# A change to a kernel

A Trainium2 kernel in raw Bass. Each change is traced through the code before it is run; then its result is given, and at the end why.

## The inputs

From the reference program:

~~~python
kernel_name = 'mk_adaln_d1_jaxref_r8_b32f40'
~~~

The reference program's inputs, by name, type and shape:

~~~text
L0_attn_u: float32 [4, 512, 128]
L0_attn_w_in: float32 [384, 128]
L0_attn_b_in: float32 [384]
L0_attn_conv_w: float32 [384, 3]
L0_attn_conv_b: float32 [384]
L0_attn_w1: float32 [64, 33]
L0_attn_b1: float32 [64]
L0_attn_w2: float32 [256, 64]
L0_attn_b2: float32 [256]
L0_attn_filt_bias: float32 [2, 128]
L0_attn_filt_decay: float32 [2, 128]
L0_attn_w_out: float32 [128, 128]
L0_attn_b_out: float32 [128]
L0_ffn_gate_weight: float32 [32, 128]
L0_ffn_e_score_correction_bias: float32 [32]
L0_ffn_experts_gate_up: float32 [32, 128, 128]
L0_ffn_experts_down: float32 [32, 128, 64]
L0_ffn_shared_gate_w: float32 [128, 128]
L0_ffn_shared_up_w: float32 [128, 128]
L0_ffn_shared_down_w: float32 [128, 128]
L0_c: float32 [4, 128]
L0_wmod: float32 [128, 768]
~~~

## The kernel

This version passes the check below. Parts that the changes do not touch are left out, as marked.

~~~python
from contextlib import ExitStack
import concourse.bass as bass
import numpy as np
from concourse import mybir
F32 = mybir.dt.float32
F32R = mybir.dt.float32r
U32 = mybir.dt.uint32
I32 = mybir.dt.int32
ALU = mybir.AluOpType
ACT = mybir.ActivationFunctionType
AX_X = mybir.AxisListType.X
P = 128
B, L, D = 4, 512, 128
NJ = L // P
NT = B * NJ
NK = NJ // 2
LH = L // 2
HB = B // 2
HW = HB * D
STEPS = 4
SLOTS = 3
ORDER = 2
GROUPS = ORDER + 1
EMB, HID = 33, 64
E, TOP_K, N_GROUP, TOPK_GROUP = 32, 6, 8, 4
GS = E // N_GROUP
ROUTED_SCALE = 2.5
INTER = 64
PAIRS = E // 2
NU = PAIRS + 1
EPS = 1e-5
MAX8 = 8
BIG = 3.0e38
FREQ = 10.0
ROUND = 1.5 * 2.0 ** 23
ROOT_BITS = float(0x5F3759DF)
TWO_PI = (6.28125, 1.9340515136718750e-03, 1.2556659146298881e-06)
PI = 3.1415925
USLOTS = 3
HSLOTS = 5
WSLOTS = 4
LAG = 3
SCALE_AT = ((0, 1), (0, 2), (0, 3))
NORMED_AT = ((0, 4), (0, 5), (0, 6), (0, 7))
TURNED_AT = ((0, 6), (0, 9))
SCALED_AT = ((0, 6), (0, 9))
LOGITS_AT = ((0, 8), (0, 11))
LOGITS_COPIED_AT = ((0, 8), (0, 11))
ROUTE_AT = ((0, 6), (1, 1), (1, 8))
WEIGHTS_TURNED_AT = ((0, 13), (1, 7), (1, 14))
WEIGHTS_COPIED_AT = ((0, 13), (1, 7), (1, 14))
LATE_CHUNK_AT = (0, 2)
EARLY_CHUNKS = 2
CHUNK = 2
def build(nc, io, out):
    ctx = ExitStack()
    with ctx:
        def sem(name):
            return ctx.enter_context(nc.semaphore(name))
        def sb(name, shape, dt=F32):
            return ctx.enter_context(nc.sbuf_tensor(name, shape, dt))
        def overlay(region, *groups):
            got, most = {}, 0
            for group in groups:
                with ExitStack() as inner:
                    words = 0
                    for name, shape, dt in group:
                        got[name] = inner.enter_context(nc.sbuf_tensor(name, shape, dt))
                        words += int(np.prod(shape[1:]))
                    most = max(most, words)
            sb(region, [P, most + 16])
            return got
        GATE_BANKS, UP_BANKS = (0, 1, 4), (2, 3, 5)
        FILTER_ODD, FILTER_EVEN = (7, 3), (6, 2)
        STEP_ODD, STEP_EVEN = (4, 2), (5, 3)
        bank = [ctx.enter_context(nc.psum_tensor(f"bank{i}", [P, 512], F32)) for i in range(8)]
        x = sb("x", [P, B, NJ, D])
        fwd_hi = sb("fwd_hi", [P, 2, NK, 2, LH], F32R)
        fwd_lo = sb("fwd_lo", [P, 2, NK, 2, LH], F32R)
        inv_hi = sb("inv_hi", [P, 2, NK, 2, LH], F32R)
        inv_lo = sb("inv_lo", [P, 2, NK, 2, LH], F32R)
        SETUP_WORDS = 2 * NJ * ORDER * D + B * L
        weights = overlay(
            "region_weights",
            [("w_hi", [P, NU, 3, D], F32R), ("w_lo", [P, NU, 3, D], F32R)],
            [("not_used", [P, 2 * NU * 3 * D - SETUP_WORDS], F32), ("h_hi", [P, NJ, ORDER * D], F32R),
             ("h_lo", [P, NJ, ORDER * D], F32R), ("h_t", [P, B, L], F32)],
        )
        w_hi, w_lo, h_hi, h_lo, h_t = (weights[k] for k in ("w_hi", "w_lo", "h_hi", "h_lo", "h_t"))
        v = sb("v", [P, B, L])
        tok_hi = sb("tok_hi", [P, NJ, B, D], F32R)
        tok_lo = sb("tok_lo", [P, NJ, B, D], F32R)
        w_stage = sb("w_stage", [P, 2, CHUNK, 3, D])
        ident = sb("ident", [P, P])
        w_in_t = sb("w_in_t", [P, GROUPS * D])
        w_out_t = sb("w_out_t", [P, D])
        w_out_g = sb("w_out_g", [P, B, D])
        gate_w_t = sb("gate_w_t", [P, E])
        cols = sb("cols", [P, 15])
        tap_bias = sb("tap_bias", [P, 3, GROUPS])
        conv_bias = sb("conv_bias", [P, 3, GROUPS])
        consts = sb("consts", [P, 16])
        rows = sb("rows", [P, 672])
        modT = sb("modT", [P, 6, B])
        stats = sb("stats", [P, NT, 6])
        mv = sb("mv", [P, NT, 2])
        var_eps = sb("var_eps", [P, NT])
        bias_col = sb("bias_col", [P, NT])
        rstd = sb("rstd", [P, NT])
        newton = sb("newton", [P, NT])
        c_t = sb("c_t", [P, B])
        silu_c = sb("silu_c", [P, B])
        sign = sb("sign", [P, B])
        big = overlay(
            "region_spectra",
            [("decay", [P, NJ, ORDER * D], F32),
             ("wmod", [P, 6 * D], F32)],
            [("y_hi", [P, SLOTS, 2, 2 * HW], F32R), ("y_lo", [P, SLOTS, 2, 2 * HW], F32R), ("gap", [P, 16], F32),
             ("odd", [P, 2 * HW], F32), ("folded", [P, 2, 2 * HW], F32)],
            [("silu_g", [P, USLOTS, L], F32), ("act", [P, USLOTS, L], F32),
             ("act_hi", [P, HSLOTS, L], F32R), ("act_lo", [P, HSLOTS, L], F32R), ("moe_t", [P, L], F32)],
        )
        mid = overlay(
            "region_gates",
            [("gates", [P, ORDER, B, L], F32)],
            [("xhat", [P, NT, D], F32), ("comb_t", [E, NT * P], F32)],
        )
        gates, xhat, comb_t = (mid[k] for k in ("gates", "xhat", "comb_t"))
        small = overlay(
            "region_products",
            [("silu_rep", [P, B, P], F32), ("ga", [P, B, D], F32),
             ("ga_sign", [P, B, D], F32), ("turns", [HID, L], F32), ("angle", [HID, L], F32)],
            [("y", [P, NK, 2, 2 * HW], F32), ("cross", [P, 2, 2 * HW], F32), ("even_odd", [P, 2, 2 * HW], F32)],
            [("scores", [P, NT, E], F32), ("biased", [P, NT, E], F32), ("group_max", [P, NT, N_GROUP + TOPK_GROUP], F32),
             ("group_left", [P, NT, N_GROUP + TOPK_GROUP], F32), ("group_in", [P, NT, N_GROUP], F32),
             ("masked", [P, NT, E + 2], F32), ("left", [P, NT, E + 2], F32), ("top8", [P, NT, MAX8], F32),
             ("weight_sum", [P, NT], F32), ("comb", [P, NT, E], F32)],
        )
        filt = overlay(
            "region_filter",
            [("pos_t", [EMB + 1, L], F32), ("w1a", [EMB + 1, HID], F32), ("w2a", [HID + 1, ORDER * D], F32),
             ("wave", [HID + 1, L], F32)],
            [("filt_c", [P, ORDER, NJ, D], F32), ("filt_s", [P, ORDER, NJ, D], F32)],
            [("pair_weights", [P, WSLOTS, L], F32)],
        )
        filt_c, filt_s, pair_weights = filt["filt_c"], filt["filt_s"], filt["pair_weights"]
        decay, wmod, y_hi, y_lo, odd, folded = (
            big[k] for k in ( "decay", "wmod", "y_hi", "y_lo", "odd", "folded"))
        silu_g, act, act_hi, act_lo = (big[k] for k in ("silu_g", "act", "act_hi", "act_lo"))
        moe_t = big["moe_t"]
        silu_rep, ga, ga_sign, turns, angle = (
            small[k] for k in ("silu_rep", "ga", "ga_sign", "turns", "angle"))
        y, cross, even_odd = small["y"], small["cross"], small["even_odd"]
        scores, biased, group_max, group_left, group_in = (
            small[k] for k in ("scores", "biased", "group_max", "group_left", "group_in"))
        masked, left, top8, weight_sum, comb = (small[k] for k in ("masked", "left", "top8", "weight_sum", "comb"))
        pos_t, w1a, w2a, wave = (filt[k] for k in ("pos_t", "w1a", "w2a", "wave"))
        h_time = decay
        x_tiles = x[:].rearrange("p b j d -> p (b j) d")
        h2 = v
        h2_hi = tok_hi[:].rearrange("p j b d -> p (j b d)").rearrange("p (b l) -> p b l", b=B)
        h2_lo = tok_lo[:].rearrange("p j b d -> p (j b d)").rearrange("p (b l) -> p b l", b=B)
        SA, CA, GA, SB, CB, GB = range(6)
        DECAY, FBIAS, BOUT, CORR = slice(0, 256), slice(256, 512), slice(512, 640), slice(640, 672)
        mod_in, filt_in, const_in, proj_in, late_in = (
            sem(n) for n in ("mod_in", "filt_in", "const_in", "proj_in", "late_in"))
        pair_in = [sem(f"pair_in{i}") for i in range(WSLOTS)]
        x_in = [sem(f"x_in{b}") for b in range(B)]
        c_in, dft_in, inv_in, conv_bias_done = sem("c_in"), sem("dft_in"), sem("inv_in"), sem("conv_bias_done")
        n_chunks = -(-NU // CHUNK)
        w_in_sem = [sem(f"w_in{i}") for i in range(2)]
        silu_c_done, rep_done, mod_mm, ga_mm, ga_copied, mod_done, ga_done, zero_done = (
            sem(n) for n in ("silu_c_done", "rep_done", "mod_mm", "ga_mm", "ga_copied", "mod_done", "ga_done", "zero_done"))
        rstd_done, xhat_done, xhat_t, h_t_done = (
            sem(n) for n in ("rstd_done", "xhat_done", "xhat_t", "h_t_done"))
        proj_mm, mid_done, gates_done, v_done = (
            sem(n) for n in ("proj_mm", "mid_done", "gates_done", "v_done"))
        z_mm, angle_in, angle_done, wave_done, decay_done, h_mm, h_done, h_hi_done, h_lo_done, filt_done = (
            sem(n) for n in ("z_mm", "angle_in", "angle_done", "wave_done", "decay_done", "h_mm", "h_done",
                             "h_hi_done", "h_lo_done", "filt_done"))
        w_hi_done, w_lo_done = sem("w_hi_done"), sem("w_lo_done")
        v_t, tok_hi_done, tok_lo_done, odd_mm, even_mm, odd_copied, folded_done, prod_done = (
            sem(n) for n in ("v_t", "tok_hi_done", "tok_lo_done", "odd_mm", "even_mm", "odd_copied", "folded_done",
                             "prod_done"))
        y_done, even_odd_done, y_hi_done, y_lo_done, inv_mm, residual_done = (
            sem(n) for n in ("y_done", "even_odd_done", "y_hi_done", "y_lo_done", "inv_mm", "residual_done"))
        logits_copied, tables_done = sem("logits_copied"), sem("tables_done")
        attn_mm, x1_done, h2_done, h2_hi_done, h2_lo_done, logits_mm, scores_done, comb_done, comb_tr, comb_t_done = (
            sem(n) for n in ("attn_mm", "x1_done", "h2_done", "h2_hi_done", "h2_lo_done", "logits_mm", "scores_done",
                             "comb_done", "comb_tr", "comb_t_done"))
        gate_mm, up_mm, down_mm, silu_done, gated_done, act_done, act_hi_done, act_lo_done = (
            sem(n) for n in ("gate_mm", "up_mm", "down_mm", "silu_done", "gated_done", "act_done",
                             "act_hi_done", "act_lo_done"))
        moe_done, moe_tr, out_done, stored = (sem(n) for n in ("moe_done", "moe_tr", "out_done", "stored"))
        dve_chain, act_chain, pool_chain = sem("dve_chain"), sem("act_chain"), sem("pool_chain")
        block = ctx.enter_context(nc.Block())
        def chunk_units(q):
            return q * CHUNK, min(NU, (q + 1) * CHUNK)
        def unit(b, u):
            return NU * b + u + 1
        def before(u):
            return u - USLOTS if u >= USLOTS else max(r for r in range(NU) if r % USLOTS == u % USLOTS) - NU
        def half_slot(u):
            return HSLOTS - 1 if u == PAIRS else u % (HSLOTS - 1)
        def half_before(u):
            return max(r for r in range(-NU, u) if half_slot(r % NU) == half_slot(u))
        def conv_place(m):
            return (GROUPS - 1, m) if m < B else ((m - B) // B, m % B)
        def conv_out(m):
            return v[:, m] if m < B else gates[:, (m - B) // B, m % B]
        def conv_bank(m):
            return bank[2 + m if m < B else m % 2 if m in step_projections(1) else 6 + m % 2]
        def step_projections(s):
            return (B + 2 * s, B + 2 * s + 1)
        def step_batches(s):
            return range(HB * (s % 2), HB * (s % 2) + HB)
        def slot(s, kt):
            return (NK * s + kt) % SLOTS
        def slot_reader(s, kt):
            q = NK * s + kt - SLOTS
            return q // NK if q >= 0 else None
        @block.sync
        def _(sp):
            def load_x(b):
                sp.dma_start(x[:, b], io["x"][b].rearrange("(j p) d -> p j d", p=P)).then_inc(x_in[b], 16)
            sp.dma_start(c_t[:], io["c_t"]).then_inc(c_in, 16)
            load_x(0)
            sp.dma_start(wmod[:], io["wmod"]).then_inc(mod_in, 16)
            load_x(1)
            sp.dma_start(w1a[:], io["w1a"]).then_inc(filt_in, 16)
            sp.dma_start(pos_t[:], io["pos_t"]).then_inc(filt_in, 16)
            load_x(2)
            load_x(3)
            sp.dma_start(cols[:], io["cols"]).then_inc(proj_in, 16)
            sp.dma_start(ident[:], io["ident"]).then_inc(proj_in, 16)
            sp.dma_start(w_in_t[:], io["w_in_t"]).then_inc(proj_in, 16)
            sp.dma_start(w_out_t[:], io["w_out_t"]).then_inc(proj_in, 16)
            sp.dma_start(w2a[:], io["w2a"]).then_inc(filt_in, 16)
            sp.dma_start(rows[:], io["rows"].rearrange("(a n) -> a n", a=1).to_broadcast([P, 672])).then_inc(const_in, 16)
            sp.dma_start(consts[:], io["consts"]).then_inc(const_in, 16)
            sp.dma_start(gate_w_t[:], io["gate_w_t"]).then_inc(late_in, 16)
            def load_weights(q):
                a, z = chunk_units(q)
                if q >= 2:
                    sp.wait_ge(w_lo_done, q - 1)
                sp.dma_start(w_stage[:, q % 2, 0:z - a], io["w_experts"][:, a:z]).then_inc(w_in_sem[q % 2], 16)
            for q in range(n_chunks - 1):
                load_weights(q)
            sp.wait_ge(prod_done, NK * STEPS)
            def store(b):
                sp.wait_ge(out_done, b)
                sp.dma_start(out[bass.ds(b - 1, 1)].rearrange("o (j p) d -> p (o j) d", p=P),
                             x[:, bass.ds(b - 1, 1)].rearrange("p o j d -> p (o j) d")).then_inc(stored, 16)
# ... lines 254 to 276 left out
        def _(pool):
            chain = [0]
            def link(ins):
                chain[0] += 1
                ins.then_inc(pool_chain, 1)
                pool.wait_ge(pool_chain, chain[0])
# ... lines 283 to 304 left out
            def split_weights(q):
                a, z = chunk_units(q)
                pool.wait_ge(w_hi_done, q + 1)
                if z * 3 * D > NU * 3 * D - SETUP_WORDS:
                    pool.wait_ge(proj_mm, GROUPS * B)
                te.tensor_tensor(w_lo[:, a:z], w_stage[:, q % 2, 0:z - a], w_hi[:, a:z].bitcast(F32),
                                 ALU.subtract).then_inc(w_lo_done, 1)
            def split_h2(b):
                pool.wait_ge(h2_hi_done, b + 1)
                te.tensor_tensor(h2_lo[:, b], h2[:, b], h2_hi[:, b].bitcast(F32),
                                 ALU.subtract).then_inc(h2_lo_done, 1)
# ... lines 316 to 341 left out
            def experts(b):
                for u in range(NU):
                    pool.wait_ge(act_hi_done, unit(b, u))
                    nc.gpsimd.tensor_tensor(act_lo[:, half_slot(u)], act[:, u % USLOTS], act_hi[:, half_slot(u)].bitcast(F32),
                                            ALU.subtract).then_inc(act_lo_done, 1)
                    if isinstance(b, int) and (b, u) == LATE_CHUNK_AT:
                        split_weights(n_chunks - 1)
                    if isinstance(b, int) and (b, u) in SCALED_AT:
                        split_h2(HB + SCALED_AT.index((b, u)))
            experts(0)
            with pool.Fori(1, B) as b:
                experts(b)
        @block.scalar
        def _(act_e):
# ... lines 356 to 375 left out
            def project(m):
                g, _ = conv_place(m)
                act_e.wait_ge(proj_mm, m + 1)
                for i, cut in enumerate((slice(0, 1), slice(1, L - 1), slice(L - 1, L))):
                    last = sc.activation(conv_out(m)[:, cut], conv_bank(m)[:, cut], ACT.Identity,
                                         bias=conv_bias[:, i, g:g + 1], scale=cols[:, 6 + g:7 + g])
                last.then_inc(mid_done, 1)
# ... lines 383 to 387 left out
            def split_weights(q):
                a, z = chunk_units(q)
                act_e.wait_ge(w_in_sem[q % 2], 16 * (q // 2 + 1))
                sc.activation(w_hi[:, a:z], w_stage[:, q % 2, 0:z - a], ACT.Copy).then_inc(w_hi_done, 1)
            def copy_odd(q, bank_odd):
                act_e.wait_ge(odd_mm, q + 1)
                if q:
                    act_e.wait_ge(folded_done, 2 * q)
                sc.activation(odd[:], bank_odd[:], ACT.Copy).then_inc(odd_copied, 1)
            def split_tokens(s, b):
                act_e.wait_ge(v_t, HB * s + b % HB + 1)
                sc.activation(tok_hi[:, :, b], bank[b % 2][:].rearrange("p (j d) -> p j d", j=NJ),
                              ACT.Copy).then_inc(tok_hi_done, 1)
# ... lines 401 to 406 left out
            def split_spectra(q):
                s, kt = divmod(q, NK)
                if slot_reader(s, kt) is not None:
                    act_e.wait_ge(inv_mm, HB * (slot_reader(s, kt) + 1))
                for par in range(2):
                    act_e.wait_ge(even_odd_done, 2 * q + par + 1)
                    sc.activation(y_hi[:, slot(s, kt), par], even_odd[:, par], ACT.Copy).then_inc(y_hi_done, 1)
# ... lines 414 to 437 left out
            def normalise(b, tiles=range(NJ)):
                act_e.wait_ge(rstd_done, b + 1)
                for j in tiles:
                    t = b * NJ + j
                    last = sc.activation(xhat[:, t], x_tiles[:, t], ACT.Identity, bias=bias_col[:, t:t + 1],
                                         scale=rstd[:, t:t + 1])
                if tiles[-1] == NJ - 1:
                    last.then_inc(xhat_done, 1)
            def scale_by_channel(b):
                act_e.wait_ge(xhat_t, B + b + 1)
                sc.activation(h2[:, b], bank[b if b < HB else 7][:], ACT.Identity, bias=modT[:, SB, b:b + 1],
                              scale=modT[:, CB, b:b + 1]).then_inc(h2_done, 1)
                act_e.wait_ge(h2_done, b + 1)
                sc.activation(h2_hi[:, b], h2[:, b], ACT.Copy).then_inc(h2_hi_done, 1)
            def batch_scores(b):
                return scores[:, b * NJ:(b + 1) * NJ].rearrange("p t e -> p (t e)")
            def logits_out(b):
                act_e.wait_ge(logits_mm, b + 1)
                if b < HB:
                    sc.activation(batch_scores(b), bank[4][:, b * NJ * E:(b + 1) * NJ * E],
                                  ACT.Sigmoid).then_inc(scores_done, 1)
                else:
                    sc.activation(batch_scores(b), bank[7][:, 0:NJ * E], ACT.Copy).then_inc(logits_copied, 1)
                if b == B - 1:
                    act_e.wait_ge(logits_copied, B - HB)
                    late = scores[:, HB * NJ:NT].rearrange("p t e -> p (t e)")
                    sc.activation(late, late, ACT.Sigmoid).then_inc(scores_done, 2)
            def weights_by_expert(b):
                act_e.wait_ge(comb_tr, b + 1)
                sc.activation(comb_t[:, b * L:(b + 1) * L], bank[7 if b else 5][0:E, :],
                              ACT.Copy).then_inc(comb_t_done, 1)
# ... lines 469 to 478 left out
            def high(b, d):
                act_e.wait_ge(act_done, unit(b, d))
                u = d % NU
                last_user = half_before(u) + d - u
                if not isinstance(b, int) or NU * b + last_user >= 0:
                    act_e.wait_ge(down_mm, unit(b, last_user))
                sc.activation(act_hi[:, half_slot(u)], act[:, u % USLOTS], ACT.Copy).then_inc(act_hi_done, 1)
            def moe_sum(b):
                act_e.wait_ge(down_mm, unit(b, -1))
                sc.activation(moe_t[:], bank[6][:], ACT.Copy, scale=modT[:, GB, bass.ds(b - 1, 1)]).then_inc(moe_done, 1)
            def experts(b, first):
                for u in range(NU):
# ... lines 491 to 496 left out
                    if isinstance(b, int):
                        if (b, u) == LATE_CHUNK_AT:
                            split_weights(n_chunks - 1)
                        if (b, u) in NORMED_AT:
                            late, half = divmod(NORMED_AT.index((b, u)), 2)
                            normalise(HB + late, range(half * NJ // 2, (half + 1) * NJ // 2))
                        if (b, u) in SCALED_AT:
                            scale_by_channel(HB + SCALED_AT.index((b, u)))
                        if (b, u) in LOGITS_COPIED_AT:
                            logits_out(HB + LOGITS_COPIED_AT.index((b, u)))
                        if (b, u) in WEIGHTS_COPIED_AT:
                            weights_by_expert(1 + WEIGHTS_COPIED_AT.index((b, u)))
# ... lines 509 to 518 left out
            def link(ins):
                chain[0] += 1
                ins.then_inc(dve_chain, 1)
                dve.wait_ge(dve_chain, chain[0])
            def tile_stats(b):
                for t in range(b * NJ, (b + 1) * NJ):
                    last = ve.bn_stats(stats[:, t], x_tiles[:, t])
                link(last)
                for t in range(b * NJ, (b + 1) * NJ):
                    last = ve.bn_aggr(mv[:, t], stats[:, t])
                link(last)
            def norm_guess(at):
                link(ve.tensor_scalar(var_eps[:, at], mv[:, at, 1], EPS, None, ALU.add))
                link(ve.tensor_scalar(rstd[:, at].bitcast(I32), var_eps[:, at].bitcast(I32), -0.5, ROOT_BITS,
                                      ALU.mult, ALU.add))
            def newton_step(at):
                link(ve.tensor_tensor(newton[:, at], rstd[:, at], rstd[:, at], ALU.mult))
                link(ve.scalar_tensor_tensor(newton[:, at], newton[:, at], -0.5, var_eps[:, at], ALU.mult, ALU.mult))
                link(ve.scalar_tensor_tensor(rstd[:, at], newton[:, at], 1.5, rstd[:, at], ALU.add, ALU.mult))
            def norm_scale(at):
                norm_guess(at)
                for _ in range(3):
                    newton_step(at)
# ... lines 542 to 585 left out
            def outer_taps(m):
                g, _ = conv_place(m)
                dst, src = conv_out(m), conv_bank(m)
                dve.wait_ge(mid_done, m + 1)
                link(ve.scalar_tensor_tensor(dst[:, 1:L], src[:, 0:L - 1], cols[:, 3 + g:4 + g], dst[:, 1:L],
                                             ALU.mult, ALU.add))
                ve.scalar_tensor_tensor(dst[:, 0:L - 1], src[:, 1:L], cols[:, 9 + g:10 + g], dst[:, 0:L - 1],
                                        ALU.mult, ALU.add).then_inc(v_done if m < B else gates_done, 1)
            def fold(q, bank_even):
                dve.wait_ge(even_mm, q + 1)
                dve.wait_ge(odd_copied, q + 1)
                ve.tensor_tensor(folded[:, 0], bank_even[:], odd[:], ALU.add).then_inc(folded_done, 1)
                ve.tensor_tensor(folded[:, 1], bank_even[:], odd[:], ALU.subtract).then_inc(folded_done, 1)
                dve.wait_ge(folded_done, 2 * q + 2)
            def rotate(kt):
                two = lambda a: a.rearrange("p (n d) -> p n d", n=ORDER)
                for side in range(2):
                    hc, hs = (two(folded[:, side, i * HW:(i + 1) * HW]) for i in ((0, 1), (1, 0))[side])
                    i = 2 * kt + side
                    cos, sin, neg = (consts[:, 4 * a + i:4 * a + i + 1] for a in (1, 2, 3))
                    ve.tensor_scalar(filt_c[:, :, i], hc, cos, None, ALU.mult)
                    link(ve.tensor_scalar(filt_s[:, :, i], hs, cos, None, ALU.mult))
                    ve.scalar_tensor_tensor(filt_c[:, :, i], hs, sin, filt_c[:, :, i], ALU.mult, ALU.add)
                    ve.scalar_tensor_tensor(filt_s[:, :, i], hc, neg, filt_s[:, :, i], ALU.mult,
                                            ALU.add).then_inc(filt_done, 1)
            def split_tokens(s, b):
                dve.wait_ge(tok_hi_done, HB * s + b % HB + 1)
                ve.tensor_tensor(tok_lo[:, :, b], bank[b % 2][:].rearrange("p (j d) -> p j d", j=NJ),
                                 tok_hi[:, :, b].bitcast(F32), ALU.subtract).then_inc(tok_lo_done, 1)
            def multiply_spectra(s, kt):
                n, q = s // 2, NK * s + kt
                shape = [P, 2, 2 * HB, D]
                tiles = lambda a: a.rearrange("p i (r d) -> p i r d", d=D)
                f = lambda a: a[:, n, 2 * kt:2 * kt + 2].unsqueeze(2).to_broadcast(shape)
                if s:
                    dve.wait_ge(even_odd_done, 2 * (q - NK) + 2)
                ve.tensor_tensor(tiles(y[:, kt]), tiles(folded[:]), f(filt_c), ALU.mult)
                ve.tensor_tensor(tiles(cross[:]), tiles(folded[:]), f(filt_s), ALU.mult).then_inc(prod_done, 1)
            def add_products(s, kt):
                dve.wait_ge(prod_done, NK * s + kt + 1)
                quarter = lambda a: a.rearrange("p side (i c) -> p (side i) c", i=2)
                dst, src = quarter(y[:, kt]), quarter(cross[:])
                ve.tensor_tensor(dst[:, 0:4:3], dst[:, 0:4:3], src[:, 1:3], ALU.subtract)
                ve.tensor_tensor(dst[:, 1:3], dst[:, 1:3], src[:, 0:4:3], ALU.add).then_inc(y_done, 1)
            def gate(s, b):
                by_parity = lambda a: a.rearrange("p (m par) -> p par m", par=2)
                dve.wait_ge(inv_mm, HB * s + b % HB + 1)
                ve.tensor_tensor(by_parity(v[:, b]), bank[6 + b % 2][:].rearrange("p (par m) -> p par m", par=2),
                                 by_parity(gates[:, s // 2, b]), ALU.mult).then_inc(v_done, 1)
            def residual(b):
                dve.wait_ge(attn_mm, b + 1)
                dve.wait_ge(ga_done, b + 1)
                ve.tensor_tensor(x[:, b].rearrange("p j d -> p (j d)"), bank[2 + b % 2][:],
                                 x[:, b].rearrange("p j d -> p (j d)"), ALU.add).then_inc(x1_done, 1)
            def second_shift(b, count):
                at = slice(b * NJ, (b + count) * NJ)
                ve.scalar_tensor_tensor(bias_col[:, at], mv[:, at, 0], -1.0, rstd[:, at],
                                        ALU.mult, ALU.mult).then_inc(rstd_done, count)
# ... lines 644 to 657 left out
            def route_experts(b):
                at = slice(b * NJ, (b + 1) * NJ)
                for s in range(GS):
                    last = ve.copy_predicated(masked[:, at, s:E:GS], group_in[:, at].bitcast(U32), biased[:, at, s:E:GS])
                link(last)
                for t in range(b * NJ, (b + 1) * NJ):
                    last = ve.max(top8[:, t], masked[:, t])
                link(last)
                for t in range(b * NJ, (b + 1) * NJ):
                    last = ve.match_replace(left[:, t], top8[:, t], masked[:, t], -BIG)
                link(last)
            def route_weights(b):
                at = slice(b * NJ, (b + 1) * NJ)
                link(ve.scalar_tensor_tensor(scores[:, at], left[:, at, 0:E], -BIG, scores[:, at], ALU.is_equal, ALU.mult))
                link(ve.tensor_reduce(weight_sum[:, at], scores[:, at], AX_X, ALU.add))
                link(ve.tensor_scalar(weight_sum[:, at], weight_sum[:, at], 1e-20, None, ALU.add))
                link(ve.reciprocal(weight_sum[:, at], weight_sum[:, at]))
                ve.scalar_tensor_tensor(comb[:, at], scores[:, at], ROUTED_SCALE,
                                        weight_sum[:, at].unsqueeze(2).to_broadcast([P, NJ, E]), ALU.mult,
                                        ALU.mult).then_inc(comb_done, 1)
# ... lines 678 to 723 left out
            def output(b):
                dve.wait_ge(moe_tr, b)
                done = x[:, bass.ds(b - 1, 1)].rearrange("p o j d -> p (o j d)")
                ve.tensor_tensor(done, bank[7][:], done, ALU.add).then_inc(out_done, 1)
# ... lines 728 to 766 left out
        def _(pe):
            te = nc.tensor
            def three(dst, stat, mov, start, stop):
                (sh, sl), (mh, ml) = stat, mov
                te.matmul(dst, sl, mh, start=start, stop=False)
                te.matmul(dst, sh, ml, start=False, stop=False)
                return te.matmul(dst, sh, mh, start=False, stop=stop)
            def halves(hi, lo, *at):
                return hi[at], lo[at]
# ... lines 776 to 789 left out
            def turn_norm(b, norm):
                late = norm and b >= HB
                pe.wait_ge(xhat_done, norm * B + b + 1)
                if not norm and b >= 2:
                    pe.wait_ge(h_t_done, b - 1)
                if late and b > HB:
                    pe.wait_ge(logits_copied, b - HB)
                for j in range(NJ):
                    last = te.transpose(bank[7 if late else b % 2][:, j * P:(j + 1) * P], xhat[:, b * NJ + j], ident[:])
                last.then_inc(xhat_t, 1)
            def project(m):
                g, b = conv_place(m)
                if m < B:
                    pe.wait_ge(h_t_done, b + 1)
                elif m == B:
                    pe.wait_ge(folded_done, 2)
                te.matmul(conv_bank(m)[:], w_in_t[:, g * D:(g + 1) * D], h_t[:, b], start=True,
                          stop=True).then_inc(proj_mm, 1)
            def forward(even, odd_bank, kt, moving):
                for par, dst, done in ((1, odd_bank, odd_mm), (0, even, even_mm)):
                    for part in range(2):
                        for j in range(NK):
                            last = three(dst[:, part * HW:(part + 1) * HW],
                                         halves(fwd_hi, fwd_lo, slice(None), par, j, part, slice(kt * P, (kt + 1) * P)),
                                         moving(par * NK + j), j == 0, j == NK - 1)
                    last.then_inc(done, 1)
# ... lines 816 to 831 left out
            def filter_forward(kt):
                forward(bank[FILTER_EVEN[kt]], bank[FILTER_ODD[kt]], kt, lambda t: (h_hi[:, t], h_lo[:, t]))
            def to_tokens(s):
                for b in step_batches(s):
                    pe.wait_ge(v_done, HB * s + b % HB + 1)
                    if s:
                        pe.wait_ge(tok_lo_done, HB * s + b % HB - 1)
                    if s == 2:
                        pe.wait_ge(gates_done, 2 + b % HB + 1)
                    for j in range(NJ):
                        par, jj = divmod(j, NK)
                        last = te.transpose(bank[b % 2][:, j * P:(j + 1) * P],
                                            v[:, b, 2 * P * jj + par:2 * P * (jj + 1):2], ident[:])
                    last.then_inc(v_t, 1)
            def step_forward(s):
                b = step_batches(s)[0]
                pe.wait_ge(tok_lo_done, HB * (s + 1))
                for kt in range(NK):
                    if s:
                        pe.wait_ge(folded_done, 2 * (NK * s + kt) + 2)
                    elif kt:
                        pe.wait_ge(folded_done, 2 * NK)
                    else:
                        pe.wait_ge(v_done, B)
                    forward(bank[STEP_EVEN[kt]], bank[STEP_ODD[kt]], kt, lambda t: (tok_hi[:, t, b:b + HB], tok_lo[:, t, b:b + HB]))
# ... lines 857 to 876 left out
            def attention_out(b):
                pe.wait_ge(v_done, (ORDER * B) + b + 1)
                pe.wait_ge(ga_done, b + 1)
                if b >= 2:
                    pe.wait_ge(x1_done, b - 1)
                for j in range(NJ):
                    last = te.matmul(bank[2 + b % 2][:, j * D:(j + 1) * D], v[:, b, j * P:(j + 1) * P], w_out_g[:, b],
                                     start=True, stop=True)
                last.then_inc(attn_mm, 1)
            def logits(b):
                pe.wait_ge(h2_done, b + 1)
                if b == 1:
                    pe.wait_ge(scores_done, b)
                for j in range(NJ):
                    dst = bank[4][:, (b * NJ + j) * E:(b * NJ + j + 1) * E] if b < HB else bank[7][:, j * E:(j + 1) * E]
                    last = te.matmul(dst, h2[:, b, j * P:(j + 1) * P], gate_w_t[:], start=True, stop=True)
                last.then_inc(logits_mm, 1)
            def weights_by_expert(b):
                pe.wait_ge(comb_done, b + 1)
                if b == 1:
                    pe.wait_ge(logits_copied, B - HB)
                if b >= 2:
                    pe.wait_ge(comb_t_done, b)
                    pe.wait_ge(out_done, 1)
                for j in range(NJ):
                    last = te.transpose(bank[7 if b else 5][0:E, j * P:(j + 1) * P], comb[:, b * NJ + j], ident[:])
                last.then_inc(comb_tr, 1)
# ... lines 904 to 936 left out
            def down(b, d):
                u = d % NU
                if u == 0 and (not isinstance(b, int) or b > 0):
                    pe.wait_ge(moe_done, b)
                pe.wait_ge(act_lo_done, unit(b, d))
                three(bank[6][:], halves(w_hi, w_lo, slice(None), u, 2), (act_hi[:, half_slot(u)], act_lo[:, half_slot(u)]),
                      u == 0, u == NU - 1).then_inc(down_mm, 1)
            def turn_sum(b):
                pe.wait_ge(moe_done, b)
                if isinstance(b, int) and b == 1:
                    pe.wait_ge(comb_t_done, 2)
                for j in range(NJ):
                    last = te.transpose(bank[7][:, j * P:(j + 1) * P], moe_t[:, j * P:(j + 1) * P], ident[:])
                last.then_inc(moe_tr, 1)
            def experts(b, first):
                tokens = (h2_hi[:, bass.ds(b, 1)].rearrange("p o l -> p (o l)"),
                          h2_lo[:, bass.ds(b, 1)].rearrange("p o l -> p (o l)"))
                for u in range(NU):
# ... lines 955 to 969 left out
                    if isinstance(b, int):
                        if (b, u) in TURNED_AT:
                            turn_norm(HB + TURNED_AT.index((b, u)), 1)
                        if (b, u) in LOGITS_AT:
                            logits(HB + LOGITS_AT.index((b, u)))
                        if (b, u) in WEIGHTS_TURNED_AT:
                            weights_by_expert(1 + WEIGHTS_TURNED_AT.index((b, u)))
# ... lines 977 to 987 left out
def kernel(**inputs):
# ... lines 989 to 1028 left out
    for name, a in arrays.items():
        feed[f"in_{name}"] = _np.ascontiguousarray(a)
        args[name] = nc.dram_tensor(f"in_{name}", a.shape, _mybir.dt.from_np(a.dtype), kind="ExternalInput").ap()
    out = nc.dram_tensor("out_0", (B, L, D), _mybir.dt.float32, kind="ExternalOutput").ap()
# ... lines 1033 to 1036 left out
~~~

## The check

Each version is built for the chip and then run in the instruction-level simulator with its race detector on. The run must end, and the outputs must be finite and agree with the reference within bounds. A version can fail by a data race, a semaphore race, a deadlock, NaN or inf, wrong values, a read of memory that it has not written, or a refusal by the build. The simulator fills memory that was never written with NaN and refuses most reads of bytes that still belong to an earlier tile.

## Change 1, to the kernel above

~~~diff
--- before.py
+++ after.py
@@ -42,10 +42,10 @@
 LAG = 3
 SCALE_AT = ((0, 1), (0, 2), (0, 3))
 NORMED_AT = ((0, 4), (0, 5), (0, 6), (0, 7))
-TURNED_AT = ((0, 6), (0, 9))
-SCALED_AT = ((0, 6), (0, 9))
-LOGITS_AT = ((0, 8), (0, 11))
-LOGITS_COPIED_AT = ((0, 8), (0, 11))
+TURNED_AT = ((0, 7), (0, 9))
+SCALED_AT = ((0, 7), (0, 9))
+LOGITS_AT = ((0, 9), (0, 11))
+LOGITS_COPIED_AT = ((0, 9), (0, 11))
 ROUTE_AT = ((0, 6), (1, 1), (1, 8))
 WEIGHTS_TURNED_AT = ((0, 13), (1, 7), (1, 14))
 WEIGHTS_COPIED_AT = ((0, 13), (1, 7), (1, 14))
~~~

### Trace

1. The diff, in order.
 - `TURNED_AT` first entry (0, 6) becomes (0, 7): the PE slot of `turn_norm(2, 1)`, which transposes xhat into bank 7 and increments `xhat_t`.
 - `SCALED_AT` first entry becomes (0, 7): on ACT `scale_by_channel(2)` (bank 7 into h2, h2_hi), on Pool `split_h2(2)` (h2_lo).
 - `LOGITS_AT` first entry (0, 8) becomes (0, 9): the PE slot of `logits(2)`, bank 7 columns 0 to 127, `logits_mm`.
 - `LOGITS_COPIED_AT` first entry becomes (0, 9): the ACT slot of `logits_out(2)`, `logits_copied`.
 - Second entries stay: turn and scale of batch 3 at (0, 9), its logits at (0, 11). No buffer, shape or semaphore is added.

2. The move of `turn_norm(2, 1)` to u=7. It waits `pe.wait_ge(xhat_done, norm * B + b + 1)` = 7. Batch 2's normalise halves sit in ACT at (0, 4) and (0, 5), both before u=7, and the second increments `xhat_done`. For b=2, `late and b > HB` is false, so there is no `logits_copied` wait. The printed waits raise no new question here.

3. The move of `scale_by_channel(2)` to ACT u=7. It waits `act_e.wait_ge(xhat_t, B + b + 1)` = 7, which the PE supplies with the third late-norm turn at its own u=7. NORMED_AT (0, 7) also lies on ACT u=7, and `NORMED_AT` is tested before `SCALED_AT`, so the second half of `normalise(3)` is issued first. It waits `rstd_done` 4, which does not come from the moved calls in any printed line. Pool follows with `pool.wait_ge(h2_hi_done, b + 1)` = 3, met by the same ACT call. This closes on the printed increments.

4. Now the PE body at b=0, u=9. Two entries fall there, and the code tests them in this order:
 `if (b, u) in TURNED_AT: turn_norm(HB + TURNED_AT.index((b, u)), 1)`
 then `if (b, u) in LOGITS_AT: logits(HB + LOGITS_AT.index((b, u)))`.
 (0, 9) is index 1 of TURNED_AT, so `turn_norm(3, 1)`; it is index 0 of LOGITS_AT, so `logits(2)`. Previously `logits(2)` was at u=8, ahead of `turn_norm(3, 1)` at u=9. Is the new order harmful?

5. Inside `turn_norm(3, 1)`: `late` is true, 3 > HB=2, so `pe.wait_ge(logits_copied, b - HB)` asks for 1. Who increments `logits_copied`? In `logits_out`, the `else` branch for b >= 2 only: `sc.activation(batch_scores(b), bank[7][:, 0:NJ * E], ACT.Copy).then_inc(logits_copied, 1)`. Batches 0 and 1 take the Sigmoid branch and increment `scores_done`. So the first increment is from `logits_out(2)`.

6. What does `logits_out(2)` need? `act_e.wait_ge(logits_mm, b + 1)` = 3. `logits_mm` rises by 1 per `logits(b)`; batches 0 and 1 give 2, and the third is `logits(2)`. That call is now on the PE queue behind `turn_norm(3, 1)`. The PE issues its waits in program order: the skill's matmul page lets only LDWEIGHTS be pulled ahead, with matmuls staying in order. The PE therefore waits for `logits_copied` >= 1, which waits for `logits_mm` >= 3, which waits for a PE instruction behind that wait. This is a closed cycle.

7. Is there also a cycle on ACT? At u=9 ACT tests `SCALED_AT` before `LOGITS_COPIED_AT`. `scale_by_channel(3)` waits `xhat_t` >= 8, given by `turn_norm(3, 1)`, which is stuck; `logits_out(2)` stands behind it. ACT is thus held as well, so even an early `logits_mm` would not free the PE.

8. Could another route satisfy the wait? No other printed statement increments `logits_copied` or `logits_mm`, and the parts of experts left out cannot be judged here. The wait is otherwise what protects bank 7: batch 2's logits are read from it before batch 3's transposes overwrite it.

9. The remaining place: batch 3 logits at (0, 11) and the weight turns at (0, 13) are never reached. No race is met earlier, since the earlier moves in steps 2 and 3 keep their waits. The forecast is that the PE stops at b=0, u=9 on `logits_copied` on every schedule, with ACT stopped on `xhat_t`: a certain deadlock ahead of any other symptom.

Verdict before the run: it deadlocks (chance of passing: 2 in 100).

### Result

The version deadlocked.

~~~text
DeadlockException: Deadlock detected!
simulate(): machine quiescent with 42 timeline(s) still parked — deadlock:
  core 0 I-1004: parked on SemWait { wait: SyncWait { sync_type: semaphore, id: 129, ant_name: Some("xhat_t"), wait_mode: sem_ge_imm, wait_value: Some(8), wait_reg: None }, receive_overhead_ns: 8 }
  core 0 I-125: parked on SemWait { wait: SyncWait { sync_type: semaphore, id: 178, ant_name: Some("act_done"), wait_mode: sem_ge_imm, wait_value: Some(11), wait_reg: None }, receive_overhead_ns: 0 }
  core 0 I-1915: parked on SemWait { wait: SyncWait { sync_type: semaphore, id: 176, ant_name: Some("silu_done"), wait_mode: sem_ge_imm, wait_value: Some(11), wait_reg: None }, receive_overhead_ns: 11 }
  core 0 I-3160: parked on SemWait { wait: SyncWait { sync_type: semaphore, id: 161, ant_name: Some("logits_copied"), wait_mode: sem_ge_imm, wait_value: Some(1), wait_reg: None }, receive_overhead_ns: 29 }
[cut]
~~~

## Trying a fix

Steps 4 to 7 found this. `logits_copied` >= 1 is the PE in `turn_norm(3, 1)`, ahead of `logits(2)` at u=9; `xhat_t` >= 8 is ACT in `scale_by_channel(3)`. Batch 3's turn and scale must follow u=9; u=10 keeps the first entries as changed. The message is cut.

~~~diff
--- before.py
+++ after.py
@@ -43,6 +43,6 @@
 SCALE_AT = ((0, 1), (0, 2), (0, 3))
 NORMED_AT = ((0, 4), (0, 5), (0, 6), (0, 7))
-TURNED_AT = ((0, 7), (0, 9))
-SCALED_AT = ((0, 7), (0, 9))
+TURNED_AT = ((0, 7), (0, 10))
+SCALED_AT = ((0, 7), (0, 10))
 LOGITS_AT = ((0, 9), (0, 11))
 LOGITS_COPIED_AT = ((0, 9), (0, 11))
~~~

The PE issues `logits(2)` at u=9 and `turn_norm(3, 1)` at u=10; ACT copies batch 2's logits before it scales batch 3. Counts and bank 7 waits stay. The new risk is that `logits(3)` at u=11 waits for ACT's u=10, a gap of one unit amid left-out expert waits. The passing kernel already has such a gap from `logits_out(2)` at u=8 to the turn at u=9, so the risk is small. Chance of passing: 93 in 100.

The patched version passed the check.

The run confirms that the patch cures the fault: batch 2's logits and their copy now precede batch 3's turn and scale. "must follow u=9" is too strong: unit 9 could serve if `LOGITS_AT` were tested before `TURNED_AT` and `LOGITS_COPIED_AT` before `SCALED_AT`, a place not run. The first entries stay as changed; batch 3's turn and scale give up one unit before its logits. Neither line was tested alone, and the patched version was not run on a chip.

## Why change 1 failed

The rule is from the code: an engine's program issues its waits in order, so a wait must not stand ahead of the call on that engine from which its increment follows. Before the change `logits(2)` at unit 8 came ahead of batch 3's turn. A chip would hang as well, since both waits are real semaphore waits in the program; the Trainium skill's page "Debugging Trainium Hangs" names unsatisfiable waits as a cause.

The trace in hindsight. The forecast of a deadlock was right. Steps 4 to 6 decided it, and step 7's loop on ACT is borne out by the parked waits.

Step 3 is false in "the third late-norm turn at its own u=7": that call is `turn_norm(2, 1)`, the first late turn, and the third with `norm` = 1 counting batches 0 and 1; the value 7 stands.

Step 8 left the cut parts of experts unjudged; the result settles that nothing there freed the wait. The patched version passed with batch 3's turn and scale one unit later and the first entries as changed, so sharing unit 9 in the order in which the bodies test the entries was the fault, not the later units of batch 2's calls by themselves.

To carry over. When call slots in a unit loop are moved, check whether two calls now share a slot or have changed places, and follow the resulting order, within a slot the order in which the body tests them, against every wait whose increment depends on a later call on that same engine.
